# A change to a kernel

A Trainium2 kernel in raw Bass. Each change is traced through the code before it is run; then its result is given, and at the end why.

## The inputs

From the reference program:

~~~python
kernel_name = 'mk_sandwich_d1_jaxref_r8_6d38cf'
~~~

The reference program's inputs, by name, type and shape:

~~~text
L0_attn_x: float32 [4, 1024, 256]
L0_attn_wq: float32 [256, 2048]
L0_attn_wk: float32 [256, 512]
L0_attn_wv: float32 [256, 64]
L0_attn_wo: float32 [256, 256]
L0_ffn_w_up_q: int32 [1024, 256]
L0_ffn_w_up_scale: float32 [1024, 4]
L0_ffn_b_up: float32 [1024]
L0_ffn_w_up_lora_a: float32 [256, 16]
L0_ffn_w_up_lora_b: float32 [16, 1024]
L0_ffn_w_down_q: int32 [256, 1024]
L0_ffn_w_down_scale: float32 [256, 16]
L0_ffn_b_down: float32 [256]
L0_ffn_w_down_lora_a: float32 [1024, 16]
L0_ffn_w_down_lora_b: float32 [16, 256]
~~~

## The kernel

This version passes the check below. Parts that the changes do not touch are left out, as marked.

~~~python
from contextlib import ExitStack
import numpy as np
import concourse.bass as bass
from concourse import mybir
F32 = mybir.dt.float32
F32R = mybir.dt.float32r
F16 = mybir.dt.float16
BF16 = mybir.dt.bfloat16
I32 = mybir.dt.int32
ALU = mybir.AluOpType
ACT = mybir.ActivationFunctionType
AX_X = mybir.AxisListType.X
P = 128
B, S, D = 4, 1024, 256
NH, NG, DQK, DV = 16, 4, 128, 16
REP = NH // NG
WIN, FRONT = 64, 32
HID, RANK = 1024, 16
QBLK = 64
THETA = 10000.0
EPS = 1e-5
CH = 512
NC = B * S // CH
HALVES = S // CH
KC = D // P
HC = HID // P
BLK = CH // WIN
KEYS = 2 * WIN + FRONT
SLOTS = NG * BLK // 2
VP = 3 * (DV + 1)
PSCALE = 2.0 ** 14
MASKED = -1e30
ROPES = NG * (REP + 1)
ROPE_ORDER = ([("q", 0, 0), ("k", 0)] + [("q", 0, h) for h in range(1, REP)] + [("k", 1)] + [("q", 1, h) for h in range(REP)]
              + [("q", 2, 0), ("q", 2, 1), ("k", 2), ("q", 2, 2), ("q", 2, 3), ("q", 3, 0), ("k", 3)]
              + [("q", 3, h) for h in range(1, REP)])
ROPE_AT = {tile: n for n, tile in enumerate(ROPE_ORDER)}
PER_CHUNK = {"rope": ROPES, "vt": 1, "vw": 1, "vf": 1, "ot": 2, "wo": 2, "xa": 2, "up": 8,
             "down": 4, "xn": 2, "wt": 3, "wu": 4, "wd": 4}
def rope(*tile):
    return ("rope", ROPE_AT[tile])
NOW, NEXT, LAST, SETUP = 0, 1, -1, "setup"
JOBS = {
    0: [(NOW, rope("q", 1, 1))],
    1: [(NOW, ("vw", 0)), (NOW, rope("q", 1, 2))],
    2: [(NOW, ("vf", 0)), (NOW, rope("q", 1, 3))],
    3: [(LAST, ("ot", 0)), (LAST, ("ot", 1)), (NOW, rope("q", 2, 0))],
    4: [(LAST, ("wo", 0)), (LAST, ("wo", 1)), (NOW, rope("q", 2, 1))],
    5: [(NOW, rope("k", 2)), (NOW, rope("q", 2, 2))],
    6: [(NOW, rope("q", 2, 3))],
    7: [(LAST, ("xa", 0)), (LAST, ("xa", 1)), (NOW, rope("q", 3, 0))],
    8: [(LAST, ("up", 0)), (LAST, ("up", 1)), (NOW, rope("k", 3)), (NOW, rope("q", 3, 1))],
    9: [(LAST, ("up", 2)), (LAST, ("up", 3)), (NOW, rope("q", 3, 2))],
    10: [(NOW, rope("q", 3, 3)), (NEXT, ("xn", 0)), (NEXT, ("xn", 1)), (LAST, ("down", 0))],
    11: [(LAST, ("down", 1)), (NEXT, rope("q", 0, 0))],
    12: [(NEXT, rope("k", 0)), (LAST, ("up", 4)), (LAST, ("up", 5)), (NEXT, rope("q", 0, 1))],
    13: [(LAST, ("up", 6)), (LAST, ("up", 7)), (NEXT, rope("q", 0, 2))],
    14: [(NEXT, rope("q", 0, 3)), (LAST, ("down", 2)), (LAST, ("down", 3))],
    15: [(NEXT, rope("k", 1)), (NEXT, ("vt", 0)), (NEXT, rope("q", 1, 0))],
}
SETUP_JOBS = {3: [("wt", 0), ("wt", 1), ("wt", 2)], 5: [("wu", 0)], 6: [("wu", 1)], 7: [("wu", 2)],
              8: [("wu", 3)], 10: [("wd", 0)], 11: [("wd", 1)], 12: [("wd", 2)], 13: [("wd", 3)]}
PROLOGUE = [(NEXT, ("xn", 0)), (NEXT, ("xn", 1)), (NEXT, rope("q", 0, 0)), (NEXT, rope("k", 0))] + [
    (NEXT, rope("q", 0, h)) for h in range(1, REP)] + [(NEXT, rope("k", 1)), (NEXT, ("vt", 0)), (NEXT, rope("q", 1, 0))]
EPILOGUE = [(LAST, (kind, n)) for kind, n in [("ot", 0), ("ot", 1), ("wo", 0), ("wo", 1), ("xa", 0), ("xa", 1)]
            + [("up", n) for n in range(4)] + [("down", 0), ("down", 1)]
            + [("up", n) for n in range(4, 8)] + [("down", 2), ("down", 3)]]
BANKS = 3
LN = 3
FIRST, MIDDLE, FINAL = "first", "middle", "final"
def jobs_of(body, slot):
    found = [j for j in JOBS[slot] if not (body == FIRST and j[0] == LAST)
             and not (body == FINAL and j[0] == NEXT)]
    if body == FIRST:
        found = [(SETUP, j) for j in SETUP_JOBS.get(slot, [])] + found
    return found
def plan_banks(jobs, before):
    n, plan = len(jobs), []
    held = dict(enumerate(before))
    for i, job in enumerate(jobs):
        bank = (i - n) % BANKS
        plan.append((job, bank, held.get(bank)))
        held[bank] = job
    return plan, [held[b] for b in range(BANKS)]
def older(jobs):
    return [(label if label == SETUP else label - 1, job) for label, job in jobs]
def build(nc, x, wq, wk, wv, wo, up_q, up_scale, b_up, up_a, up_b, down_q, down_scale, b_down,
          down_a, down_b, tables, mask01, mask2, ident32, ident16, out):
    ctx = ExitStack()
    with ctx:
        def sb(name, shape, dt=F32):
            return ctx.enter_context(nc.sbuf_tensor(name, shape, dt))
        def sem(name):
            return ctx.enter_context(nc.semaphore(name))
        wq_hl = [sb(f"wq_{p}", [P, KC, NH * DQK], F32R) for p in "hl"]
        wk_hl = [sb(f"wk_{p}", [P, KC, NG * DQK], F32R) for p in "hl"]
        wv_hl = [sb(f"wv_{p}", [P, KC, NG * DV], F32R) for p in "hl"]
        wo_hl = [sb(f"wo_{p}", [P, 2, D], F32R) for p in "hl"]
        wup_hl = [sb(f"wup_{p}", [P, KC, HID], F32R) for p in "hl"]
        wdn_hl = [sb(f"wdn_{p}", [P, HC, D], F32R) for p in "hl"]
# ... lines 101 to 108 left out
        m2 = sb("m2", [P, 2 * KEYS], BF16)
        xa = sb("xa", [P, 4, D])
        xt_hl = [sb(f"xt_{p}", [P, KC, CH], F32R) for p in "hl"]
        turned = sb("turned", [P, 2, CH])
        straight = sb("straight", [P, 2, CH])
        qrot = sb("qrot", [P, 2, BLK, REP, WIN])
        kwin = sb("kwin", [P, NG, BLK, KEYS])
        kfront = sb("kfront", [P, FRONT])
        vt = sb("vt", [4 * DV, WIN + CH])
        vtf = sb("vtf", [4 * DV, 4 * FRONT])
        vwin = sb("vwin", [P, BLK, NG, VP], BF16)
# ... lines 120 to 155 left out
        ring = [ctx.enter_context(nc.psum_tensor(f"ring{b}", [P, CH], F32)) for b in range(BANKS)]
        ps_s = ctx.enter_context(nc.psum_tensor("ps_s", [P, 2, 512], F32))
        ps_t = ctx.enter_context(nc.psum_tensor("ps_t", [P, 1024], F32))
        ps_v = ctx.enter_context(nc.psum_tensor("ps_v", [P, 512], F32))
        done = {k: sem(f"{k}_done") for k in PER_CHUNK}
        high = {k: sem(f"{k}_high") for k in ("xn", "ot", "xa", "wu", "wd", "vw", "vf")}
        taken = {k: sem(f"{k}_taken") for k in PER_CHUNK}
        swapped = sem("halves_swapped")
# ... lines 164 to 168 left out
        exp_done = sem("exp_done")
        pf_done = sem("front_probs_gathered")
        t_done = sem("prob_transposed")
        ph_done = sem("prob_high_done")
        pl_done = sem("prob_low_done")
        pv_done = sem("pv_done")
        os_done = sem("pv_summed")
        r_done = sem("sums_inverted")
        o_done = sem("heads_normalised")
        v_carry = sem("value_carried")
        v_step = sem("value_parts")
        ln_step = [sem(f"ln{i}_steps") for i in range(4)]
        rstd_done = [sem(f"ln{i}_rstd") for i in range(4)]
        shift_done = [sem(f"ln{i}_shift") for i in range(4)]
        xn_done = sem("x_normalised")
        z_done = sem("attention_normalised")
        x1_done = sem("x1_done")
        x1n_done = sem("x1_normalised")
        x2h_done = sem("hidden_high_done")
        x2l_done = sem("hidden_low_done")
        y_norm = sem("network_normalised")
        x1_free = sem("x1_free")
        stored = [sem(f"stored{i}") for i in range(2)]
        ld_x = sem("x_loaded")
        ld_x1 = sem("x_reloaded")
        ld_cs = sem("tables_loaded")
        ld_m = sem("masks_loaded")
        ld_w = {k: sem(f"{k}_loaded") for k in ("wk", "wq0", "wq1", "wq2", "wq3", "wv", "wo", "ident",
                                                 "small", "upq", "downq", "rank")}
        w_hi = sem("weights_high")
        w_lo = sem("weights_low")
        fill_step = sem("fill_steps")
        gates = {e.engine: sem(f"gate{i}") for i, e in enumerate((nc.tensor, nc.vector, nc.gpsimd))}
        zeroed = sem("zeroed")
        padded = sem("factors_zeroed")
        deq_done = sem("dequantised")
        WSEQ = ["wq0", "wk", "wv", "wq1", "wq2", "wq3", "wo"]
        x_v = x.rearrange("b (c t p) d -> (b c) p t d", p=P, t=4)
        out_v = out.rearrange("b (c f t p) d -> (b c) f p t d", p=P, f=2, t=2)
        def count(c, label, kind, n):
            if label == SETUP:
                return n + 1
            per = PER_CHUNK[kind]
            return c * per + (label * per + n + 1)
        def half_of(c, label):
            return (c + label) % HALVES
        def sets(c, n):
            return c * SLOTS + (n + 1)
        def over_chunks(e, body_of):
            body_of(0, FIRST)
            with e.Fori(1, NC - 1) as c:
                body_of(c, MIDDLE)
            body_of(NC - 1, FINAL)
        def planned(body):
            jobs = [j for n in range(SLOTS) for j in jobs_of(body, n)]
            plan, tail = plan_banks(jobs, older(PROLOGUE[-BANKS:]))
            by_slot, at = [], 0
            for n in range(SLOTS):
                k = len(jobs_of(body, n))
                by_slot.append(plan[at:at + k])
                at += k
            return by_slot, tail
        prologue = plan_banks(PROLOGUE, [None] * BANKS)[0]
        tail = planned(FINAL)[1]
        epilogue = plan_banks(EPILOGUE, older(tail))[0]
        def held(e, q, value):
            e.wait_ge(q, value)
            e.sem_inc(gates[e.engine], 1)
        block = ctx.enter_context(nc.Block())
        @block.sync
        def _(sp):
            def load_x(c, waited):
                if waited:
                    sp.wait_ge(done["xn"], count(c, NOW, "xn", 1))
                    sp.dma_start(xa[:, :, :], x_v[bass.ds(c + 1, 1)].rearrange("a p t d -> p (a t) d")).then_inc(ld_x, 16)
                else:
                    sp.dma_start(xa[:, :, :], x_v[0]).then_inc(ld_x, 16)
            def load_tables(c, label):
                src = tables[bass.ds(half_of(c, label), 1)] if not isinstance(c, int) else \
                    tables[half_of(c, label):half_of(c, label) + 1]
                sp.dma_start(cs[:, :, :], src.rearrange("a p t n -> p (a t) n")).then_inc(ld_cs, 16)
            def load_masks(c, label):
                src = mask01[bass.ds(half_of(c, label), 1)] if not isinstance(c, int) else \
                    mask01[half_of(c, label):half_of(c, label) + 1]
                sp.dma_start(m01[:, :, :], src.rearrange("a p t n -> p (a t) n")).then_inc(ld_m, 16)
            def load_wq(g):
                if g >= 2:
                    sp.wait_ge(w_lo, WSEQ.index(f"wq{g - 2}") + 1)
                sp.dma_start(wq_st[:, g % 2, :, :],
                             wq.rearrange("(k p) n -> p k n", p=P)[:, :, g * 512:(g + 1) * 512]
                             ).then_inc(ld_w[f"wq{g}"], 16)
            def store(c, f):
                sp.wait_ge(x1_free, c * 2 + (f - 2 + 2))
                at = out_v[bass.ds(c - 1, 1), f].rearrange("a p t d -> p (a t) d")
                sp.dma_start(at, yo[:, 2 * f:2 * f + 2, :]).then_inc(stored[f], 16)
            def setup_loads():
# ... lines 265 to 268 left out
                sp.dma_start(id16[:, :], ident16).then_inc(ld_w["ident"], 16)
                sp.dma_start(wk_st, wk.rearrange("(k p) n -> p k n", p=P)).then_inc(ld_w["wk"], 16)
                load_wq(0)
                load_tables(0, NOW)
                sp.dma_start(wv_st, wv.rearrange("(k p) n -> p k n", p=P)).then_inc(ld_w["wv"], 16)
                load_masks(0, NOW)
                sp.dma_start(m2[:, :], mask2).then_inc(ld_w["ident"], 16)
                load_wq(1)
                for hh in range(2):
                    sp.dma_start(wo_st[:, hh, :], wo.rearrange("(a hh d) n -> hh a d n", hh=2, d=DV)[hh]
                                 ).then_inc(ld_w["wo"], 16)
                sp.dma_start(bup[:, :], b_up.rearrange("(k p) -> p k", p=P), allow_slow_non_contiguous=True
                             ).then_inc(ld_w["small"], 16)
# ... lines 282 to 288 left out
            def setup_loads_late():
                sp.wait_ge(w_lo, len(WSEQ))
                sp.dma_start(deq.bitcast(I32).rearrange("p (k n) -> p k n", k=HC),
                             up_q.rearrange("(k p) n -> p k n", p=P)).then_inc(ld_w["upq"], 16)
                sp.wait_ge(padded, 1)
                sp.dma_start(upb_st[0:RANK, :], up_b).then_inc(ld_w["rank"], 16)
                sp.dma_start(dnb_st[0:RANK, :], down_b).then_inc(ld_w["rank"], 16)
            def setup_loads_last():
                sp.wait_ge(done["wu"], 4)
                sp.dma_start(deq.bitcast(I32).rearrange("p (k n) -> p k n", k=KC),
                             down_q.rearrange("(k p) n -> p k n", p=P)).then_inc(ld_w["downq"], 16)
            def body_of(c, body):
                if body != FINAL:
                    load_x(c, True)
                if body == FIRST:
                    setup_loads_late()
                    setup_loads_last()
                else:
                    sp.wait_ge(x1_free, c * 2 - 1)
                    sp.dma_start(x1, x_v[bass.ds(c - 1, 1)].rearrange("a p t d -> p (a t) d")
                                 ).then_inc(ld_x1, 16)
                if body != FINAL:
                    sp.wait_ge(taken["rope"], count(c, NOW, "rope", ROPES - 1))
                    sp.wait_ge(sin_done, count(c, NOW, "rope", ROPES - 1))
                    load_tables(c, NEXT)
                if body != FIRST:
                    store(c, 0)
                if body != FINAL:
                    sp.wait_ge(s_done, sets(c, SLOTS - 4))
                    load_masks(c, NEXT)
                if body != FIRST:
                    store(c, 1)
# ... lines 321 to 329 left out
        def _(pe):
            PASSES = ((0, 0), (0, 1), (1, 0))
            def claim(c, before):
                if before is not None:
                    label, (kind, n) = before
                    held(pe, taken[kind], count(c, label, kind, n))
            def scores(c, n, body):
                g, s = divmod(n, NG)
                if s == 0:
                    pe.wait_ge(k_step, c * (4 * NG) + 4 * g + 4)
                    pe.wait_ge(rot_done, count(c, NOW, *rope("q", g, REP - 1)))
                if n == 0:
                    pe.wait_ge(ld_m, c * 16 + 16)
# ... lines 343 to 355 left out
            def transposes(c, m, body):
                pe.wait_ge(exp_done, sets(c, m))
                if body != FIRST or m:
                    pe.wait_ge(pl_done, sets(c, m - 1))
                for k in range(4):
                    pe.transpose(ps_t[:, k * P:(k + 1) * P], prob[:, k, 0:P], id32[:, :])
                pe.wait_ge(pf_done, sets(c, m))
                pe.transpose(ps_t[:, 4 * P:5 * P], pfront[:, :], id32[:, :]).then_inc(t_done, 1)
# ... lines 364 to 385 left out
            def three_passes(to, terms, start=True):
                for i, (a, b) in enumerate(terms):
                    for j, (pa, pb) in enumerate(PASSES):
                        mm = pe.matmul(to, a[pa], b[pb], start=start and i == 0 and j == 0,
                                       stop=i == len(terms) - 1 and j == len(PASSES) - 1)
                return mm
            def job(c, plan):
# ... lines 393 to 395 left out
                if kind == "rope":
                    tile = ROPE_ORDER[n]
                    if n == 0:
                        pe.wait_ge(taken["xn"], count(c, label, "xn", KC - 1))
                    if isinstance(c, int) and c + label == 0:
                        name = "wk" if tile[0] == "k" else f"wq{tile[1]}"
                        pe.wait_ge(w_lo, WSEQ.index(name) + 1)
                    if tile[0] == "k":
                        w, at = wk_hl, tile[1] * DQK
                    else:
                        w, at = wq_hl, (tile[1] * REP + tile[2]) * DQK
                    mm = three_passes(to[:, :], [([t[:, k, at:at + DQK] for t in w], [t[:, k, :] for t in xt_hl])
                                                 for k in range(KC)])
                elif kind == "xn":
                    pe.wait_ge(xn_done, c * 1 + (label + 1))
                    if isinstance(c, int) and c < 0:
                        pe.wait_ge(ld_w["ident"], 48)
                    for t in range(4):
                        mm = pe.transpose(to[:, t * P:(t + 1) * P], xa[:, t, n * P:(n + 1) * P], id32[:, :])
                elif kind == "vt":
                    if isinstance(c, int) and c < 0:
                        pe.wait_ge(w_lo, WSEQ.index("wv") + 1)
                    mm = three_passes(to[0:NG * DV, :], [([t[:, k, :] for t in wv_hl], [t[:, k, :] for t in xt_hl])
                                                         for k in range(KC)])
                elif kind == "vw":
                    held(pe, taken["vt"], count(c, label, "vt", 0))
                    for w in range(BLK):
                        mm = pe.transpose(to[:, w * 64:(w + 1) * 64], vt[:, w * WIN:(w + 2) * WIN],
                                          id32[0:64, 0:64])
                elif kind == "vf":
                    mm = pe.transpose(to[:, 0:64], vtf[:, :], id32[0:64, 0:64])
                elif kind == "ot":
                    pe.wait_ge(o_done, c * NG + (label + 1) * NG)
                    for b in range(4):
                        mm = pe.transpose(to[:, b * P:(b + 1) * P], oall[:, 4 * n + b, :], id32[:, :])
                elif kind == "wo":
                    if n == 0:
                        pe.wait_ge(taken["ot"], count(c, label, "ot", 1))
                    for i in range(2):
                        t = 2 * n + i
                        mm = three_passes(to[:, i * D:(i + 1) * D],
                                          [([o[:, hh, t * P:(t + 1) * P] for o in ot_hl], [w[:, hh, :] for w in wo_hl])
                                           for hh in range(2)])
                elif kind == "xa":
                    pe.wait_ge(x1n_done, c * 2 + (2 * label + 2))
                    for t in range(4):
                        mm = pe.transpose(to[:, t * P:(t + 1) * P], zn[:, t, n * P:(n + 1) * P], id32[:, :])
                elif kind == "up":
                    if n == 0:
                        pe.wait_ge(taken["xa"], count(c, label, "xa", 1))
                    f, h0 = n // 4, 2 * (n % 4)
                    for i in range(2):
                        at = (h0 + i) * P
                        mm = three_passes(to[:, i * 256:(i + 1) * 256],
                                          [([w[:, k, at:at + P] for w in wup_hl],
                                            [o[:, k, f * 256:(f + 1) * 256] for o in ot_hl]) for k in range(KC)])
                elif kind == "down":
                    pe.wait_ge(x2l_done, count(c, label, "up", 4 * (n // 2) + 3))
                    i = n % 2
                    mm = three_passes(to[:, 0:D], [([o[:, k, i * P:(i + 1) * P] for o in x2_hl],
# ... lines 456 to 486 left out
            def body_of(c, body):
                slots, _ = planned(body)
                for n in range(SLOTS):
                    scores(c, n, body)
                    if body != FIRST or n >= 1:
                        transposes(c, n - 1, body)
                    if n == 1 and body != FIRST:
                        values(c, n - 2, body)
                    for plan in slots[n]:
                        job(c, plan)
                    if n >= 2 or (n == 0 and body != FIRST):
                        values(c, n - 2, body)
# ... lines 499 to 506 left out
        def hi_lo(kind, n, bank):
            to = ring[bank][:, :]
            if kind == "xn":
                return [t[:, n, :] for t in xt_hl], to
            if kind == "xa":
                return [t[:, n, :] for t in ot_hl], to
            if kind == "ot":
                return [t[:, :, n * 256:(n + 1) * 256].rearrange("p h (b q) -> p b h q", q=WIN) for t in ot_hl], \
                    to.rearrange("p (b h q) -> p b h q", b=4, h=2)
            if kind == "wu":
                return [t[:, n // 2, (n % 2) * 512:(n % 2 + 1) * 512] for t in wup_hl], to
            return [t[:, 2 * n:2 * n + 2, :] for t in wdn_hl], to.rearrange("p (k n) -> p k n", k=2)
# ... lines 519 to 532 left out
        def _(act):
            def exp(c, n):
                act.wait_ge(max_done, sets(c, n))
                if not (isinstance(c, int) and c == 0 and n == 0):
                    act.wait_ge(t_done, sets(c, n - 1))
                for k in range(4):
                    e = nc.scalar.activation(prob[:, k, :],
                                             ps_s[:, k // 2, (k % 2) * KEYS:(k % 2 + 1) * KEYS],
                                             ACT.Exp, bias=nmax[:, n % 2, k:k + 1])
                e.then_inc(exp_done, 1)
            def prob_high(c, m):
                act.wait_ge(t_done, sets(c, m))
                nc.scalar.activation(p_hl[0][:, m % 2, :], ps_t[:, 0:5 * P], ACT.Copy, scale=PSCALE
                                     ).then_inc(ph_done, 1)
            def split_weight(name):
                i = WSEQ.index(name)
                act.wait_ge(ld_w[name], 32 if name == "wo" else 16)
                for src, parts in weight(name):
                    e = nc.scalar.activation(parts[0], src, ACT.Copy)
                e.then_inc(w_hi, 1)
            def item(c, plan):
                (label, (kind, n)), bank, _ = plan
                ps = ring[bank]
                act.wait_ge(done[kind], count(c, label, kind, n))
                if kind == "rope":
                    if not (isinstance(c, int) and c + label == 0 and n < 2):
                        act.wait_ge(rot_done, count(c, label, kind, n - 2))
                    nc.scalar.activation(turned[0:64, n % 2, :], ps[64:128, :], ACT.Copy)
                    nc.scalar.activation(turned[64:128, n % 2, :], ps[0:64, :], ACT.Copy).then_inc(swapped, 1)
                elif kind == "vt":
                    if isinstance(c, int) and c < 0:
                        act.wait_ge(zeroed, 1)
                    else:
                        nc.scalar.activation(vt[:, 0:WIN], vt[:, CH:CH + WIN], ACT.Copy).then_inc(v_carry, 1)
                        act.wait_ge(v_carry, c + (label + 0))
                    nc.scalar.activation(vtf[:, :].rearrange("p (k n) -> p k n", k=4),
                                         ps[0:64, 0:FRONT].unsqueeze(1).broadcast_to([64, 4, FRONT]), ACT.Copy)
                    nc.scalar.activation(vt[:, WIN:], ps[0:64, :], ACT.Copy).then_inc(taken["vt"], 1)
                elif kind == "vw":
                    nc.scalar.activation(vwin[:, :, :, 0:DV], ps[:, :].rearrange("p (w g d) -> p w g d", g=NG, d=DV),
                                         ACT.Copy).then_inc(high["vw"], 1)
                elif kind == "vf":
                    nc.scalar.activation(vfp[:, 0, :], ps[:, 0:64], ACT.Copy).then_inc(high["vf"], 1)
                elif kind == "wo":
                    act.wait_ge(shift_done[1], count(c, label, "wo", n))
                    for i in range(2):
                        e = normalise(1, zn[:, 2 * n + i, :], ps[:, i * D:(i + 1) * D], 2 * n + i)
                    e.then_inc(taken["wo"], 1)
                elif kind == "up":
                    if n >= 2:
                        act.wait_ge(x2l_done, count(c, label, kind, n - 2))
                    for i in range(2):
                        h = 2 * (n % 4) + i
                        e = nc.scalar.activation(x2f[:, n % 2, i * 256:(i + 1) * 256], ps[:, i * 256:(i + 1) * 256],
                                                 ACT.Relu, bias=bup[:, h:h + 1])
                    e.then_inc(taken["up"], 1)
                elif kind == "wt":
                    act.wait_ge(padded, 1)
                    if n == 0:
                        nc.scalar.activation(upa_t[0:RANK, :], ps[0:RANK, 0:256], ACT.Copy).then_inc(taken["wt"], 1)
                    else:
                        nc.scalar.activation(dna_t[0:RANK, (n - 1) * 512:n * 512], ps[0:RANK, :], ACT.Copy
                                             ).then_inc(taken["wt"], 1)
                else:
                    parts, src = hi_lo(kind, n, bank)
                    nc.scalar.activation(parts[0], src, ACT.Copy).then_inc(high[kind], 1)
            def normalise(i, to, src, t):
                return nc.scalar.activation(to, src, ACT.Identity, bias=nmr[:, i, t:t + 1], scale=rstd[:, i, t:t + 1])
            def normalise_x(c, label):
                act.wait_ge(shift_done[0], c + (label + 1))
                for t in range(4):
                    e = normalise(0, xa[:, t, :], xa[:, t, :], t)
                e.then_inc(xn_done, 1)
            def normalise_x1(c):
                for f in range(2):
                    act.wait_ge(shift_done[2], c * 2 + (2 * LAST + f + 1))
                    for t in (2 * f, 2 * f + 1):
                        e = normalise(2, zn[:, t, :], x1[:, t, :], t)
                    e.then_inc(x1n_done, 1)
            def normalise_y(c, label, n):
                act.wait_ge(shift_done[3], c * 2 + (2 * label + n + 1))
                for i in range(2):
                    t = 2 * n + i
                    e = normalise(3, yo[:, t, :], yo[:, t, :], t)
                e.then_inc(y_norm, 1)
            def body_of(c, body):
                slots, _ = planned(body)
                for n in range(SLOTS):
                    if body != FIRST or n:
                        prob_high(c, n - 1)
                    exp(c, n)
                    if n:
                        for (label, (kind, k)), _, _ in slots[n - 1]:
                            if kind == "down" and k % 2:
                                normalise_y(c, label, k // 2)
                    if n == 6 and body != FIRST:
                        normalise_x1(c)
                    if n == 9 and body != FINAL:
                        normalise_x(c, NEXT)
                    for plan in sorted(slots[n], key=lambda plan: plan[0][1][0] == "wo"):
                        if plan[0][1][0] != "down":
                            item(c, plan)
            normalise_x(-1, NEXT)
            act.wait_ge(ld_w["small"], 96)
            for name in WSEQ[:3]:
                split_weight(name)
            for i, plan in enumerate(prologue):
                if i == 5:
                    split_weight("wq1")
                item(-1, plan)
            for name in WSEQ[4:]:
                split_weight(name)
            over_chunks(act, body_of)
            prob_high(NC - 1, SLOTS - 1)
            for plan in epilogue:
                kind, n = plan[0][1]
                if kind != "down":
                    item(NC, plan)
                    if (kind, n) == ("wo", 1):
                        normalise_x1(NC)
                elif n % 2:
                    normalise_y(NC, LAST, n // 2)
        @block.vector
        def _(dve):
            V = nc.vector
            def maxima(c, n):
                dve.wait_ge(s_done, sets(c, n))
                V.tensor_reduce(nmax[:, n % 2, :].rearrange("p (b r) -> p b r", b=2),
                                ps_s[:, :, 0:2 * KEYS].rearrange("p b (r k) -> p b r k", r=2),
                                AX_X, ALU.max, negate=True).then_inc(max_done, 1)
            def prob_low(c, m):
                dve.wait_ge(ph_done, sets(c, m))
                V.scalar_tensor_tensor(p_hl[1][:, m % 2, :], ps_t[:, 0:5 * P], PSCALE, p_hl[0][:, m % 2, :],
                                       ALU.mult, ALU.subtract).then_inc(pl_done, 1)
            def sum_parts(c, m, body):
                m = m % SLOTS if m >= 0 else m
                g, s = divmod(m % SLOTS, NG)
                dve.wait_ge(pv_done, sets(c, m))
                if s == 0 and not (body == FIRST and m == 0):
                    dve.wait_ge(o_done, c * NG + (m // NG))
                V.tensor_reduce(osum[:, s, :, :], ps_v[:, 0:4 * VP].rearrange("p (k a n) -> p k n a", k=4, a=3),
                                AX_X, ALU.add).then_inc(os_done, 1)
            def normalise_heads(c, m, body):
# ... lines 676 to 683 left out
                if g == 0 and body != FIRST:
                    dve.wait_ge(done["ot"], count(c, LAST, "ot", 1))
                V.tensor_tensor(oall[:, :, g * 32:(g + 1) * 32].rearrange("p b (r d) -> p b r d", r=2),
                                all16[:, :, 0:DV].rearrange("p (b r) d -> p b r d", r=2),
                                rsum[:, :].rearrange("p (b r) -> p b r", r=2).unsqueeze(3).broadcast_to([P, BLK, 2, DV]),
                                ALU.mult).then_inc(o_done, 1)
            def ln_stats(i, srcs, t0, before):
                q, n = ln_step[i], len(srcs)
                for t, src in enumerate(srcs):
                    e = V.bn_stats(st[:, i, t0 + t, :], src)
                e.then_inc(q, 1)
                held(dve, q, before + 1)
                for t in range(n):
                    e = V.bn_aggr(mv[:, i, t0 + t, :], st[:, i, t0 + t, :])
                e.then_inc(q, 1)
                dve.wait_ge(q, before + 2)
                V.tensor_scalar(minus_mean[:, i, t0:t0 + n].unsqueeze(2), mv[:, i, t0:t0 + n, 0:1], -1.0, None,
                                ALU.mult)
                V.tensor_scalar(vareps[:, i, t0:t0 + n].unsqueeze(2), mv[:, i, t0:t0 + n, 1:2], EPS, None,
                                ALU.add).then_inc(q, 1)
            def stats_x(c, label):
                dve.wait_ge(ld_x, c * 16 + 16 * (label + 1))
                ln_stats(0, [xa[:, t, :] for t in range(4)], 0, c * LN + LN * label)
            def stats_x1(c):
                for f in range(2):
                    dve.wait_ge(x1_done, c * 2 + (2 * LAST + f + 1))
                    ln_stats(2, [x1[:, 2 * f + i, :] for i in range(2)], 2 * f, c * (2 * LN) + (2 * LAST + f) * LN)
            def split_weight(name):
                i = WSEQ.index(name)
                dve.wait_ge(w_hi, i + 1)
                for src, parts in weight(name):
                    e = V.tensor_tensor(parts[1], src, parts[0], ALU.subtract)
                e.then_inc(w_lo, 1)
            def dequant(n):
                q, w = (up_q, down_q)[n], deq.bitcast(I32)
                dve.wait_ge(ld_w[("upq", "downq")[n]], 16)
                dve.wait_ge(ld_w["small"], 96)
                tiles, sc = ((HC, scu), (KC, scd))[n]
                wide = 2048 // tiles
                for k in range(tiles):
                    v = w[:, k * wide:(k + 1) * wide].rearrange("p (b n) -> p b n", n=QBLK)
                    o = deq[:, k * wide:(k + 1) * wide].rearrange("p (b n) -> p b n", n=QBLK)
                    e = V.scalar_tensor_tensor(o, v, -7.5, sc[:, k, :].unsqueeze(2).broadcast_to([P, wide // QBLK, QBLK]),
                                               ALU.add, ALU.mult)
                e.then_inc(deq_done, 1)
            def cosines(c, label, n, bank):
                dve.wait_ge(swapped, count(c, label, "rope", n))
                if n == 0:
                    dve.wait_ge(ld_cs, c * 16 + 16 * (label + 1))
                if not (isinstance(c, int) and c + label == 0 and n < 2):
                    dve.wait_ge(rot_done, count(c, label, "rope", n - 2))
                V.tensor_tensor(straight[:, n % 2, :], ring[bank][:, :], cs[:, 0, :], ALU.mult
                                ).then_inc(taken["rope"], 1)
            def rotate(c, label, n):
                tile = ROPE_ORDER[n]
                g = tile[1]
                dve.wait_ge(sin_done, count(c, label, "rope", n))
                dve.wait_ge(taken["rope"], count(c, label, "rope", n))
                first = isinstance(c, int) and c + label == 0
                if tile[0] == "q":
                    if not (first and g < 2):
                        dve.wait_ge(s_done, c * SLOTS + (label * SLOTS + NG * g - NG))
                    V.tensor_tensor(qrot[:, g % 2, :, tile[2], :],
                                    straight[:, n % 2, :].rearrange("p (b n) -> p b n", n=WIN),
                                    turned[:, n % 2, :].rearrange("p (b n) -> p b n", n=WIN),
                                    ALU.add).then_inc(rot_done, 1)
                    return
                k4 = c * (4 * NG) + (label * 4 * NG + 4 * g)
                own = kwin[:, g, :, WIN:2 * WIN]
                if not first:
                    dve.wait_ge(s_done, c * SLOTS + (label * SLOTS - SLOTS + NG * g + NG))
                    V.tensor_copy(kwin[:, g, 0, 0:WIN], own[:, BLK - 1, :]).then_inc(k_step, 1)
                else:
                    V.memset(kwin[:, g, 0, 0:WIN], 0.0).then_inc(k_step, 1)
                if not (first and g == 0):
                    dve.wait_ge(k_step, k4)
                V.tensor_tensor(kfront[:, :], straight[:, n % 2, 0:FRONT], turned[:, n % 2, 0:FRONT], ALU.add
                                ).then_inc(k_step, 1)
                dve.wait_ge(k_step, k4 + 2)
                half = half_of(c, label)
                if isinstance(c, int):
                    to = kwin[:, g, :, (2 - half) * WIN:(2 - half) * WIN + FRONT]
                else:
                    to = kwin[:, g, :, bass.ds(half * (-WIN) + 2 * WIN, FRONT)]
                V.tensor_scalar(to, kfront[:, :].unsqueeze(1).broadcast_to([P, BLK, FRONT]), 1.0, None, ALU.mult
                                ).then_inc(k_step, 1)
                dve.wait_ge(k_step, k4 + 3)
                V.tensor_tensor(own, straight[:, n % 2, :].rearrange("p (b n) -> p b n", n=WIN),
                                turned[:, n % 2, :].rearrange("p (b n) -> p b n", n=WIN), ALU.add
                                ).then_inc(rot_done, 1)
                dve.wait_ge(rot_done, count(c, label, "rope", n))
                V.tensor_copy(kwin[:, g, 1:BLK, 0:WIN], own[:, 0:BLK - 1, :]).then_inc(k_step, 1)
            def item(c, plan):
                (label, (kind, n)), bank, _ = plan
                ps = ring[bank]
                if kind == "rope":
                    cosines(c, label, n, bank)
                elif kind in ("xn", "ot", "xa", "wu", "wd"):
                    dve.wait_ge(high[kind], count(c, label, kind, n))
                    parts, src = hi_lo(kind, n, bank)
                    V.tensor_tensor(parts[1], src, parts[0], ALU.subtract).then_inc(taken[kind], 1)
                elif kind == "vw":
                    b = c * 7
                    dve.wait_ge(high["vw"], count(c, label, kind, n))
                    if not (isinstance(c, int) and c == 0):
                        dve.wait_ge(v_step, b)
                    else:
                        dve.wait_ge(zeroed, 1)
                    rest = vrest.rearrange("p (w g d) -> p w g d", g=NG, d=DV)
                    part = [vwin[:, :, :, i * (DV + 1):i * (DV + 1) + DV] for i in range(3)]
                    V.tensor_tensor(rest, ps[:, :].rearrange("p (w g d) -> p w g d", g=NG, d=DV), part[0],
                                    ALU.subtract).then_inc(taken["vw"], 1)
                    dve.wait_ge(taken["vw"], count(c, label, kind, n))
                    V.tensor_copy(part[1], rest).then_inc(v_step, 1)
                    dve.wait_ge(v_step, b + 1)
                    V.tensor_tensor(part[2], rest, part[1], ALU.subtract).then_inc(v_step, 1)
                elif kind == "vf":
                    b = c * 7
                    dve.wait_ge(high["vf"], count(c, label, kind, n))
                    V.tensor_tensor(vfrest[:, :], ps[:, 0:64], vfp[:, 0, :], ALU.subtract).then_inc(taken["vf"], 1)
                    dve.wait_ge(taken["vf"], count(c, label, kind, n))
                    V.tensor_copy(vfp[:, 1, :], vfrest[:, :]).then_inc(v_step, 1)
                    dve.wait_ge(v_step, b + 3)
                    V.tensor_tensor(vfp[:, 2, :], vfrest[:, :], vfp[:, 1, :], ALU.subtract).then_inc(v_step, 1)
                    dve.wait_ge(v_step, b + 4)
                    half = half_of(c, label)
                    for t in range(4):
                        rows = slice(32 * t, 32 * t + 32)
                        if isinstance(c, int):
                            to = vdiag[rows, half, :, t * VP:(t + 1) * VP]
                        else:
                            to = vdiag[rows, bass.ds(half, 1), :, t * VP:(t + 1) * VP].rearrange("p a g n -> p (a g) n")
                        e = V.tensor_scalar(to.rearrange("p g (a n) -> p g a n", a=3)[:, :, :, 0:DV],
                                            vfp[rows, :, :].rearrange("p a (g d) -> p g a d", g=NG), 1.0, None, ALU.mult)
                    e.then_inc(v_step, 3)
                elif kind == "wo":
                    dve.wait_ge(done["wo"], count(c, label, kind, n))
                    ln_stats(1, [ps[:, i * D:(i + 1) * D] for i in range(2)], 2 * n, count(c, label, kind, n - 1) * LN)
                elif kind == "up":
                    dve.wait_ge(taken["up"], count(c, label, kind, n))
                    V.tensor_copy(x2_hl[0][:, 2 * (n % 4):2 * (n % 4) + 2, :],
                                  x2f[:, n % 2, :].rearrange("p (k n) -> p k n", k=2)).then_inc(x2h_done, 1)
                elif kind == "down":
                    dve.wait_ge(done["down"], count(c, label, kind, n))
                    f, i = divmod(n, 2)
                    if i == 0:
                        dve.wait_ge(stored[f], c * 16 + (16 * label + 16))
                    V.tensor_tensor(yo[:, n, :], ps[:, 0:D], bdn[:, :], ALU.add).then_inc(taken["down"], 1)
                    if i == 1:
                        dve.wait_ge(taken["down"], count(c, label, kind, n))
                        ln_stats(3, [yo[:, 2 * f + i, :] for i in range(2)], 2 * f, c * (2 * LN) + (2 * label + f) * LN)
            waiting = []
            def flush(c):
                if waiting:
                    rotate(c, *waiting.pop())
            def items(c, plans):
                for plan in plans:
                    label, (kind, n) = plan[0]
                    if kind == "vt":
                        flush(c)
                        continue
                    item(c, plan)
                    if kind == "rope":
                        flush(c)
                        waiting.append((label, n))
            def body_of(c, body):
                waiting[:] = [(NOW, ROPE_AT[("q", 1, 0)])]
                slots, _ = planned(body)
                for n in range(SLOTS):
                    if body != FIRST or n >= 3:
                        sum_parts(c, n - 3, body)
                    maxima(c, n)
                    if body != FIRST or n:
                        prob_low(c, n - 1)
                    flush(c)
                    if body != FIRST or n >= 3:
                        normalise_heads(c, n - 3, body)
                    if n == 5 and body != FIRST:
                        stats_x1(c)
                    if body == FIRST and n == 4:
                        dequant(0)
                    if body == FIRST and n == 9:
                        dequant(1)
                    items(c, slots[n])
                    if n == 8 and body != FINAL:
                        stats_x(c, NEXT)
                if body == FIRST:
                    dve.wait_ge(done["wd"], 4)
                    dve.sem_inc(x1_free, 1)
            V.memset(vwin[:, :, :, :], 0.0).then_inc(fill_step, 1)
            dve.wait_ge(fill_step, 1)
            V.memset(vwin[:, :, :, DV:DV + 1], 1.0)
            V.memset(minus_half[:, :], -0.5)
            V.memset(vdiag[:, :, :, :], 0.0)
            V.memset(vt[:, 0:WIN], 0.0).then_inc(fill_step, 1)
            dve.wait_ge(fill_step, 2)
            for t in range(4):
                e = V.memset(vdiag[32 * t:32 * t + 32, :, :, t * VP + DV:t * VP + DV + 1], 1.0)
            e.then_inc(zeroed, 1)
            stats_x(-1, NEXT)
            for name in WSEQ[:3]:
                split_weight(name)
            items(-1, prologue[:5])
            split_weight("wq1")
            items(-1, prologue[5:])
            for name in WSEQ[4:]:
                split_weight(name)
            over_chunks(dve, body_of)
            sum_parts(NC - 1, SLOTS - 3, FINAL)
            prob_low(NC - 1, SLOTS - 1)
            sum_parts(NC - 1, SLOTS - 2, FINAL)
            sum_parts(NC - 1, SLOTS - 1, FINAL)
            normalise_heads(NC - 1, SLOTS - 1, FINAL)
            for plan in epilogue:
                item(NC, plan)
                if plan[0][1] == ("wo", 1):
                    stats_x1(NC)
        @block.gpsimd
        def _(pool):
            G = nc.gpsimd
            def item(c, plan):
                label, (kind, n) = plan[0]
                if kind == "rope":
                    pool.wait_ge(swapped, count(c, label, "rope", n))
                    if n == 0:
                        pool.wait_ge(ld_cs, c * 16 + 16 * (label + 1))
                    G.tensor_tensor(turned[:, n % 2, :], turned[:, n % 2, :], cs[:, 1, :], ALU.mult
                                    ).then_inc(sin_done, 1)
                elif kind == "up":
                    pool.wait_ge(x2h_done, count(c, label, kind, n))
                    k = 2 * (n % 4)
                    G.tensor_tensor(x2_hl[1][:, k:k + 2, :], x2f[:, n % 2, :].rearrange("p (k n) -> p k n", k=2),
                                    x2_hl[0][:, k:k + 2, :], ALU.subtract).then_inc(x2l_done, 1)
                elif kind == "down" and n % 2:
                    power(3, n - 1, 2, c * 2 + (2 * label + n // 2))
                elif kind == "wo":
                    power(1, 2 * n, 2, count(c, label, kind, n - 1))
            def residual(c, plan):
                label, (kind, n) = plan[0]
                if n == 0:
                    pool.wait_ge(ld_x1, c * 16 + 16 * (label + 1))
                pool.wait_ge(taken["wo"], count(c, label, kind, n))
                G.tensor_tensor(x1[:, 2 * n:2 * n + 2, :], x1[:, 2 * n:2 * n + 2, :], zn[:, 2 * n:2 * n + 2, :],
                                ALU.add).then_inc(x1_done, 1)
            def power(i, t0, n, before):
                pool.wait_ge(ln_step[i], before * LN + LN)
                G.tensor_tensor(rstd[:, i, t0:t0 + n], vareps[:, i, t0:t0 + n], minus_half[:, 0:n], ALU.pow
                                ).then_inc(rstd_done[i], 1)
                pool.wait_ge(rstd_done[i], before + 1)
                G.tensor_tensor(nmr[:, i, t0:t0 + n], minus_mean[:, i, t0:t0 + n], rstd[:, i, t0:t0 + n], ALU.mult
                                ).then_inc(shift_done[i], 1)
            def power_x(c, label):
                power(0, 0, 4, c + label)
            def power_x1(c):
                for f in range(2):
                    power(2, 2 * f, 2, c * 2 + (2 * LAST + f))
            def gather_front(c, n):
                pool.wait_ge(exp_done, sets(c, n))
                if not (isinstance(c, int) and c == 0 and n == 0):
                    pool.wait_ge(t_done, sets(c, n - 1))
                pool.sem_inc(gates[pool.engine], 1)
                G.tensor_copy(pfront[:, :].rearrange("p (k n) -> p k n", k=4), prob[:, :, P:KEYS]
                              ).then_inc(pf_done, 1)
            def finish(c, label, n):
                pool.wait_ge(y_norm, c * 2 + (2 * label + n + 1))
                G.tensor_tensor(yo[:, 2 * n:2 * n + 2, :], yo[:, 2 * n:2 * n + 2, :], x1[:, 2 * n:2 * n + 2, :],
                                ALU.add).then_inc(x1_free, 1)
            def body_of(c, body):
                slots, _ = planned(body)
                for n in range(SLOTS):
                    gather_front(c, n)
                    if body == FIRST and n == 2:
                        pool.wait_ge(w_lo, len(WSEQ))
                        pool.wait_ge(v_step, 3)
                        G.memset(scratch[:, 2048:4608], 0.0).then_inc(padded, 1)
                    if n:
                        for (label, (kind, k)), _, _ in slots[n - 1]:
                            if kind == "down" and k % 2:
                                finish(c, label, k // 2)
                    if n == 5 and body != FIRST:
                        power_x1(c)
                    for plan in slots[n]:
                        item(c, plan)
                    if n == 8 and body != FINAL:
                        power_x(c, NEXT)
                    for plan in slots[n]:
                        if plan[0][1][0] == "wo":
                            residual(c, plan)
            pool.wait_ge(zeroed, 1)
            power_x(-1, NEXT)
            for plan in prologue:
                item(-1, plan)
            over_chunks(pool, body_of)
            for plan in epilogue:
                item(NC, plan)
                kind, n = plan[0][1]
                if kind == "wo":
                    residual(NC, plan)
                    if n == 1:
                        power_x1(NC)
                if kind == "down" and n % 2:
                    finish(NC, LAST, n // 2)
def constants():
    freq = (1.0 / THETA ** (np.arange(0, DQK, 2)[:DQK // 2].astype(np.float32) / DQK)).astype(np.float32)
    ang = np.outer(np.arange(S, dtype=np.float32), freq).T
    scale = np.float32(float(DQK) ** -0.25)
    cos, sin = np.cos(ang) * scale, np.sin(ang) * scale
    tables = np.stack([np.concatenate([cos, cos]), np.concatenate([-sin, sin])], 1)
    tables = tables.reshape(P, 2, HALVES, CH).transpose(2, 0, 1, 3)
    q = np.arange(P) % WIN
    half_masks = []
    for blk in range(3):
        row = WIN * blk + q[:, None]
        band_keys = WIN * (blk - 1) + np.arange(2 * WIN)[None, :]
        band = (band_keys >= 0) & (band_keys <= row) & (band_keys > row - WIN)
        front_keys = np.arange(FRONT)[None, :]
        front = front_keys <= row - WIN
        ok = np.concatenate([band, front], 1)
        half_masks.append(np.tile(np.where(ok, 0.0, MASKED), (1, 2)))
    mask01 = np.stack([np.stack([half_masks[0], half_masks[1]], 1), np.stack([half_masks[2]] * 2, 1)])
    return (np.ascontiguousarray(tables, dtype=np.float32), mask01, half_masks[2], np.eye(P))
_INS = ["L0_attn_x", "L0_attn_wq", "L0_attn_wk", "L0_attn_wv", "L0_attn_wo", "L0_ffn_w_up_q",
        "L0_ffn_w_up_scale", "L0_ffn_b_up", "L0_ffn_w_up_lora_a", "L0_ffn_w_up_lora_b", "L0_ffn_w_down_q",
        "L0_ffn_w_down_scale", "L0_ffn_b_down", "L0_ffn_w_down_lora_a", "L0_ffn_w_down_lora_b"]
def kernel(**inputs):
# ... lines 1009 to 1016 left out
    args = [nc.dram_tensor(f"in_{k}", a.shape, mybir.dt.from_np(a.dtype), kind="ExternalInput").ap()
            for k, a in arrays.items()]
    out = nc.dram_tensor("out", (B, S, D), F32, kind="ExternalOutput").ap()
# ... lines 1020 to 1023 left out
~~~

## The check

Each version is built for the chip and then run in the instruction-level simulator with its race detector on. The run must end, and the outputs must be finite and agree with the reference within bounds. A version can fail by a data race, a semaphore race, a deadlock, NaN or inf, wrong values, a read of memory that it has not written, or a refusal by the build. The simulator fills memory that was never written with NaN and refuses most reads of bytes that still belong to an earlier tile.

## Change 1, to the kernel above

~~~diff
--- before.py
+++ after.py
@@ -31,7 +31,7 @@
 PSCALE = 2.0 ** 14
 MASKED = -1e30
 ROPES = NG * (REP + 1)
-ROPE_ORDER = ([("q", 0, 0), ("k", 0)] + [("q", 0, h) for h in range(1, REP)] + [("k", 1)] + [("q", 1, h) for h in range(REP)]
+ROPE_ORDER = ([("k", 0), ("q", 0, 0)] + [("q", 0, h) for h in range(1, REP)] + [("q", 1, 0), ("k", 1)] + [("q", 1, h) for h in range(1, REP)]
               + [("q", 2, 0), ("q", 2, 1), ("k", 2), ("q", 2, 2), ("q", 2, 3), ("q", 3, 0), ("k", 3)]
               + [("q", 3, h) for h in range(1, REP)])
 ROPE_AT = {tile: n for n, tile in enumerate(ROPE_ORDER)}
@@ -41,27 +41,27 @@
     return ("rope", ROPE_AT[tile])
 NOW, NEXT, LAST, SETUP = 0, 1, -1, "setup"
 JOBS = {
-    0: [(NOW, rope("q", 1, 1))],
-    1: [(NOW, ("vw", 0)), (NOW, rope("q", 1, 2))],
-    2: [(NOW, ("vf", 0)), (NOW, rope("q", 1, 3))],
+    0: [(NOW, rope("k", 1)), (NOW, rope("q", 1, 1))],
+    1: [(NOW, ("vw", 0)), (NOW, ("vf", 0)), (NOW, rope("q", 1, 2))],
+    2: [(NOW, rope("q", 1, 3))],
     3: [(LAST, ("ot", 0)), (LAST, ("ot", 1)), (NOW, rope("q", 2, 0))],
     4: [(LAST, ("wo", 0)), (LAST, ("wo", 1)), (NOW, rope("q", 2, 1))],
     5: [(NOW, rope("k", 2)), (NOW, rope("q", 2, 2))],
     6: [(NOW, rope("q", 2, 3))],
-    7: [(LAST, ("xa", 0)), (LAST, ("xa", 1)), (NOW, rope("q", 3, 0))],
-    8: [(LAST, ("up", 0)), (LAST, ("up", 1)), (NOW, rope("k", 3)), (NOW, rope("q", 3, 1))],
-    9: [(LAST, ("up", 2)), (LAST, ("up", 3)), (NOW, rope("q", 3, 2))],
+    7: [(LAST, ("xa", 0)), (LAST, ("xa", 1)), (NOW, rope("q", 3, 0)), (LAST, ("up", 0))],
+    8: [(LAST, ("up", 1)), (LAST, ("up", 2)), (NOW, rope("k", 3)), (NOW, rope("q", 3, 1))],
+    9: [(LAST, ("up", 3)), (NOW, rope("q", 3, 2))],
     10: [(NOW, rope("q", 3, 3)), (NEXT, ("xn", 0)), (NEXT, ("xn", 1)), (LAST, ("down", 0))],
-    11: [(LAST, ("down", 1)), (NEXT, rope("q", 0, 0))],
-    12: [(NEXT, rope("k", 0)), (LAST, ("up", 4)), (LAST, ("up", 5)), (NEXT, rope("q", 0, 1))],
+    11: [(NEXT, rope("k", 0)), (LAST, ("down", 1)), (NEXT, rope("q", 0, 0))],
+    12: [(LAST, ("up", 4)), (LAST, ("up", 5)), (NEXT, rope("q", 0, 1))],
     13: [(LAST, ("up", 6)), (LAST, ("up", 7)), (NEXT, rope("q", 0, 2))],
-    14: [(NEXT, rope("q", 0, 3)), (LAST, ("down", 2)), (LAST, ("down", 3))],
-    15: [(NEXT, rope("k", 1)), (NEXT, ("vt", 0)), (NEXT, rope("q", 1, 0))],
+    14: [(LAST, ("down", 2)), (LAST, ("down", 3)), (NEXT, rope("q", 0, 3))],
+    15: [(NEXT, ("vt", 0)), (NEXT, rope("q", 1, 0))],
 }
 SETUP_JOBS = {3: [("wt", 0), ("wt", 1), ("wt", 2)], 5: [("wu", 0)], 6: [("wu", 1)], 7: [("wu", 2)],
               8: [("wu", 3)], 10: [("wd", 0)], 11: [("wd", 1)], 12: [("wd", 2)], 13: [("wd", 3)]}
-PROLOGUE = [(NEXT, ("xn", 0)), (NEXT, ("xn", 1)), (NEXT, rope("q", 0, 0)), (NEXT, rope("k", 0))] + [
-    (NEXT, rope("q", 0, h)) for h in range(1, REP)] + [(NEXT, rope("k", 1)), (NEXT, ("vt", 0)), (NEXT, rope("q", 1, 0))]
+PROLOGUE = [(NEXT, ("xn", 0)), (NEXT, ("xn", 1)), (NEXT, rope("k", 0)), (NEXT, rope("q", 0, 0))] + [
+    (NEXT, rope("q", 0, h)) for h in range(1, REP)] + [(NEXT, ("vt", 0)), (NEXT, rope("q", 1, 0))]
 EPILOGUE = [(LAST, (kind, n)) for kind, n in [("ot", 0), ("ot", 1), ("wo", 0), ("wo", 1), ("xa", 0), ("xa", 1)]
             + [("up", n) for n in range(4)] + [("down", 0), ("down", 1)]
             + [("up", n) for n in range(4, 8)] + [("down", 2), ("down", 3)]]
@@ -202,7 +202,7 @@
         zeroed = sem("zeroed")
         padded = sem("factors_zeroed")
         deq_done = sem("dequantised")
-        WSEQ = ["wq0", "wk", "wv", "wq1", "wq2", "wq3", "wo"]
+        WSEQ = ["wk", "wq0", "wv", "wq1", "wq2", "wq3", "wo"]
         x_v = x.rearrange("b (c t p) d -> (b c) p t d", p=P, t=4)
         out_v = out.rearrange("b (c f t p) d -> (b c) f p t d", p=P, f=2, t=2)
         def count(c, label, kind, n):
@@ -833,19 +833,16 @@
                         dve.wait_ge(taken["down"], count(c, label, kind, n))
                         ln_stats(3, [yo[:, 2 * f + i, :] for i in range(2)], 2 * f, c * (2 * LN) + (2 * label + f) * LN)
             waiting = []
-            def flush(c):
-                if waiting:
-                    rotate(c, *waiting.pop())
+            def flush(c, keep=0):
+                while len(waiting) > keep:
+                    rotate(c, *waiting.pop(0))
             def items(c, plans):
                 for plan in plans:
                     label, (kind, n) = plan[0]
-                    if kind == "vt":
-                        flush(c)
-                        continue
+                    if kind == "rope":
+                        flush(c, 1)
+                        waiting.append((label, n))
                     item(c, plan)
-                    if kind == "rope":
-                        flush(c)
-                        waiting.append((label, n))
             def body_of(c, body):
                 waiting[:] = [(NOW, ROPE_AT[("q", 1, 0)])]
                 slots, _ = planned(body)
@@ -886,6 +883,7 @@
             items(-1, prologue[:5])
             split_weight("wq1")
             items(-1, prologue[5:])
+            flush(-1, 1)
             for name in WSEQ[4:]:
                 split_weight(name)
             over_chunks(dve, body_of)
@@ -960,10 +958,10 @@
                         for (label, (kind, k)), _, _ in slots[n - 1]:
                             if kind == "down" and k % 2:
                                 finish(c, label, k // 2)
+                    for plan in slots[n]:
+                        item(c, plan)
                     if n == 5 and body != FIRST:
                         power_x1(c)
-                    for plan in slots[n]:
-                        item(c, plan)
                     if n == 8 and body != FINAL:
                         power_x(c, NEXT)
                     for plan in slots[n]:
~~~

### Trace

1. The hunks, in order:
   - `ROPE_ORDER`: `k0` before `q00`, `q10` before `k1`. Indices become k0=0, q00..q03=1..4, q10=5, k1=6, q11..q13=7..9; the rest and the total of 20 stay.
   - `JOBS`, `PROLOGUE`: k1 moves to slot 0 as NOW; vf to slot 1; up0 to slot 7, up2 to slot 8; NEXT k0 to slot 11; down2/down3 ahead of q03 in slot 14. The prologue shrinks to 9. Ring banks and `taken`/`done` are touched.
   - `WSEQ`: wk and wq0 swap (`w_hi`, `w_lo`).
   - DVE `flush`/`items`: a rotation may lag by two ropes (`straight`, `turned`, `rot_done`). One `flush(-1, 1)` is added.
   - Pool: items run before `power_x1`.

2. Ring plan. `planned` always starts from `older(PROLOGUE[-BANKS:])`, so every chunk carrying NEXT jobs must end with the same three. The prologue ends q03, vt, q10. Slots 14 and 15 end down3, q03, vt, q10. With `bank = (i - n) % BANKS` both put q03, vt, q10 in banks 0, 1, 2. In the body k1 takes bank 0 after q03, q11 bank 1 after vt, vw bank 2 after q10, vf bank 0 after k1. FINAL passes its own tail to the epilogue through `older(tail)`. Lines 393-395 of `job` are left out; the plan itself is consistent.

3. Weights. ACT and DVE both split `WSEQ[:3]`, now wk, wq0, wv. PE k0 waits `w_lo` >= 1 and q00 >= 2. `load_wq(2)` reuses wq0's half and waits `WSEQ.index("wq0") + 1` = 2, which is wq0's new position. SP loads wk before wq0. ACT splits wq1 before prologue item 5, q02; DVE splits it after `prologue[:5]`, which ends at q01. Those points match. `weight` is left out, but it is called by name.

4. Prologue with the new queue. Can ACT starve on `rot_done`?
   - k0 (n=0): waiting becomes [0], then cosines. q00: `flush(c, 1)` keeps 0, waiting [0,1].
   - q01 (n=2): flush rotates 0, waiting [1,2]. ACT's n=2 waits `rot_done` count 1, supplied before DVE blocks on `swapped` for n=2.
   - The wq1 split runs with [1,2] pending; ACT needs no rotation for it.
   - q02 rotates 1, q03 rotates 2, vt finds no branch in `item`, q10 (n=5) rotates 3 and leaves [4,5].
   - `flush(-1, 1)` rotates 4 and leaves q10. `body_of` then resets waiting to exactly q10.

   In general `flush(c, 1)` leaves at most n-1 before n is appended, so n-2 is rotated before `cosines` waits on it. `pop(0)` keeps the rotation order that the counts assume.

5. Body boundary in a middle chunk. Slot 14 appends q03; slot 15's `flush(c)` rotates it; q10 is then appended alone. The reset to `(NOW, q10)` names the same rope. The next chunk's scores(0) wait for `k_step` c*16+4 and the rope count of q03, index 4. k0 was rotated in slot 12 and q03 in slot 15, so both arrive.

6. k1 in slot 0. Does it clobber keys or arrive late? DVE slot 0 rotates q10, then runs cosines 6 and 7; slot 1's flush rotates 6 and 7. The overwrite of `kwin[:, 1]` waits `s_done` at c*16 - 16 + 4 + 4 = c*16 - 8, which covers the previous chunk's slots 4 to 7. For c=0, `first` is true and the memset branch runs, followed by `wait_ge(k_step, 4)`, already met by k0. scores(4) waits `k_step` c*16+8 and q13's count 10; q13 is queued in slot 2 and rotated in slot 3. ACT's k1 needs rotation 4, q11 rotation 5, q12 rotation 6, each on an earlier DVE flush. `half_of(c, NOW)` is also what k2 uses. xt still holds this chunk until slot 10's xn, whose PE transposes follow q33.

7. vf in slot 1. Could it replace `vdiag` or `vwin` while the old chunk's values still read them? PE executes values(c, -2) at the end of slot 0 and, by `if n == 1 and body != FIRST`, values(c, -1) before slot 1's jobs. vw and vf therefore issue after the last old reader. The Trainium skill's TensorE page states that MATMULs complete in program order, so `done["vf"]` covers those reads before ACT, then DVE, write. vf reads `vtf` after vw's `held(pe, taken["vt"], ...)`, and ACT writes vtf before that increment. `v_step` still counts vw 2, vf 1+1+3, total 7. Pool's `wait_ge(v_step, 3)` in FIRST is met sooner, by the same instruction. The body of `values` is left out.

8. up0 in slot 7. PE needs `taken["xa"]` twice. DVE's slot 7 prelude needs maxima(7), `ph_done` for 6 and pv for 4; PE issues scores(7) and transposes(6) before its jobs, and values(4) ran in slot 6. xa0 and xa1 can drain, then q30, then up0. ACT up2 waits `x2l_done` of up0, which Pool handles in slot 7; up3 waits for up1, handled in slot 8. `down` 0 in slot 10 follows up3 in slot 9. x2_hl is rewritten by up4 only after PE's down1 in slot 11, through done, ACT's `taken["up"]` and DVE.

9. NEXT k0 in slot 11. It waits for new tables; SP loads them after the cosine and sine of rope 19, both in slot 10. As n=0, k0 carries the `ld_cs` and `taken["xn"]` waits ahead of q00. ACT's n=0 needs rotation 18 (q32, flushed in slot 10) and n=1 needs rotation 19 (q33, flushed at slot 11's start). kwin[0] waits `s_done` c*16+4; q00's rotation waits c*16+12, and maxima(12) precedes it. `k_step` for k0 waits c*16+16, met since k3 was rotated in slot 9. In the final chunk all of these are filtered out.

10. Two lagging rotations and memory. straight[n%2] is rewritten only after `rot_done` of n-2, and turned[n%2] by ACT under the same count. Pending n-1 and n use opposite halves. rotate waits own `taken["rope"]` and Pool's `sin_done`, so the read after write is ordered by semaphore, as the Trainium skill's VectorE page asks.

11. Pool order in slot 5. The items are k2 and q22, needing `swapped` from ACT slot 5. ACT needs rotations 10 and 11, flushed by DVE in slots 4 and 5 ahead of `stats_x1`. `stats_x1` needs only `x1_done` from Pool's slot 4 residual. ACT consumes power_x1's result in slot 6, after its slot 5 items. No cycle appears. In slot 14, down2/down3 before q03 need up7's `x2l_done` from slot 13; Pool's power waits only on DVE statistics preceding q03.

12. Weighing. No fault was met. The riskiest new access is DVE's overwrite of `kwin[:, 1]` inside the current chunk; `dve.wait_ge(s_done, c * SLOTS + (label * SLOTS - SLOTS + NG * g + NG))` orders it after the last readers, and the scores' `k_step` wait holds the next ones. The residual risk is aliasing in the omitted buffer declarations. The forecast is a pass.

Verdict before the run: it passes the check (chance of passing: 88 in 100).

### Result

The version passed the check.

## Why change 1 passed

A near version deadlocked:

~~~text
DeadlockException: Deadlock detected!
simulate(): machine quiescent with 10 timeline(s) still parked — deadlock:
  Core 0: DVE waits for PE, PE waits for DVE.
  The program has branches, so an instruction said to be still to come may never run.
  Core 0: DVE is stuck at I-4247 (TensorReduce, kernel.py:660): scores_done (Sem137) is 0 and must be >= 1. PE I-250 (Matmult, kernel.py:351) would add 1, but comes 6 instructions after I-244, where PE is stuck; 47 more instructions would add to it.
[cut]
~~~

From that version to this one:

~~~diff
--- before.py
+++ after.py
@@ -884,4 +884,5 @@
             split_weight("wq1")
             items(-1, prologue[5:])
+            flush(-1, 1)
             for name in WSEQ[4:]:
                 split_weight(name)
~~~

The easiest place to break is the hand-over from prologue to first chunk. With `flush(c, 1)` a rotation may now lag two ropes, so `items(-1, prologue[5:])` ends with q03 (index 4) and q10 (index 5) both in `waiting`. `body_of` then runs `waiting[:] = [(NOW, ROPE_AT[("q", 1, 0)])]` and keeps only q10. The line `flush(-1, 1)` rotates q03 first, so nothing is lost.

The near version lacks only that line. Ropes 0 to 3 are rotated, q03 is dropped, and `rot_done` stays at 4. In slot 0 PE's `scores` waits `rot_done` for q03, which is 5. DVE enters `maxima(c, 0)` before its slot 0 `flush(c)` and waits `s_done` >= 1. The message shows that wait at 0, with PE stuck 6 instructions before the matmul that would raise it. It does not name PE's semaphore; `rot_done` is the likely one.

The deciding rule comes from the code: rotations still queued at the reset must be exactly the one the reset names. In later chunks slot 15's `flush(c)` rotates q03 before q10 is appended, so the reset loses nothing there.

On a chip. No chip run of this version is shown, and a pass in the simulator leaves that open.

The trace in hindsight. The forecast was right. Step 4 decided it: it counted `[4,5]`, saw `flush(-1, 1)` "rotates 4 and leaves q10", and matched that to the reset; step 5 checked the later boundaries.

Step 2 is false in "In the body k1 takes bank 0 after q03, q11 bank 1 after vt, vw bank 2 after q10, vf bank 0 after k1". That holds for FIRST (36 jobs). MIDDLE has 43 jobs and FINAL 34, so k1 takes bank 2 after q10, q11 bank 0 after q03, vw bank 1 after vt, vf bank 2 after k1. The plan still carries the true holders.

Steps 2, 3 and 7 touch left-out parts of `job`, `weight` and `values`; the pass settles those doubts in the simulator, and step 12's aliasing doubt.

To carry over. When a change lets a software queue of deferred work grow deeper, check every place that resets the queue by hand: the entries left there at that point must be exactly those the reset restores, at the prologue as well as at each chunk boundary.
